# A change to a kernel

A Trainium2 kernel in raw Bass. Each change is traced through the code before it is run; then its result is given, and at the end why.

## The inputs

The reference program's inputs, by name, type and shape:

~~~text
x: float32 [384, 1024]
src: int32 [6528]
dst: int32 [6528]
edge_type_5: int32 [6528]
L0_gnn_edge_type_weights: float32 [4]
L0_gnn_wq: float32 [1024, 1024]
L0_gnn_bq: float32 [1024]
L0_gnn_wk: float32 [1024, 1024]
L0_gnn_bk: float32 [1024]
L0_gnn_wv: float32 [1024, 1024]
L0_gnn_bv: float32 [1024]
L0_gnn_wiq: float32 [1024, 1024]
L0_gnn_biq: float32 [1024]
L0_gnn_wik: float32 [1024, 1024]
L0_gnn_bik: float32 [1024]
L0_gnn_wiv: float32 [1024, 1024]
L0_gnn_biv: float32 [1024]
L0_gnn_wo: float32 [1024, 1024]
L0_gnn_bo: float32 [1024]
~~~

## The kernel

This version passes the check below. Parts that the changes do not touch are left out, as marked.

~~~python
from contextlib import ExitStack
import numpy as np
import concourse.bass as bass
from concourse import mybir
F32 = mybir.dt.float32
F32R = mybir.dt.float32r
F16 = mybir.dt.float16
BF16 = mybir.dt.bfloat16
I32 = mybir.dt.int32
ALU = mybir.AluOpType
ACT = mybir.ActivationFunctionType
P = 128
N = 384
F = 1024
H = 16
D = F // H
NT = N // P
KT = F // P
PAIRS = H // 2
E = 6528
ET = E // P
EG = 4
GROUPS = -(-ET // EG)
DST_ROW = 64
NW = 3 + 3 + 1
SLABS = NW * KT
HALF = 512
GS = F // HALF
KS = KT // GS
RAW = 3
RING = 4
AHEAD = RING - 1
EPS = 1e-5
LOW = -3.0e38
SCALE = 1.0 / float(np.sqrt(D))
UNWRITTEN = -1.0
# ... lines 37 to 43 stand in the diff
UNIT_ORDER = [0, 6, 1, 7, 2, 8, 3, 9, 4, 10, 5, 11, 12]
assert 2 * CHAIN == NT + ET and LATE == 6 * EG and sorted(UNIT_ORDER) == list(range(GROUPS))
LO_ALL = QK0 + TILES_AHEAD + 3
def tiles_of(group):
    return range(group * EG, min((group + 1) * EG, ET))
def gat_kernel(nc, slabs, x, edge_cols, edge_rows, edge_weights, biases, bo, out):
    with ExitStack() as ctx:
        def sb(name, shape, dt):
            return ctx.enter_context(nc.sbuf_tensor(name, shape, dt))
        def sem(name):
            return ctx.enter_context(nc.semaphore(name))
        x_sb = sb("x_sb", [P, NT, F], F32)
# ... lines 56 to 62 left out
        raw = sb("raw", [P, RAW, F], F32)
        w_hi = sb("w_hi", [P, RING, F], F32R)
        w_lo = sb("w_lo", [P, RING, F], F32R)
# ... lines 66 to 71 left out
        pt_hi = sb("pt_hi", [P, NT, N], F32R)
        pt_lo = sb("pt_lo", [P, NT, N], F32R)
        work2 = sb("work2", [P, NT * N + N], F32)
        bias = sb("bias", [P, 6 * KT], F32)
        cols_i = sb("cols_i", [P, 3, ET], I32)
        cols = sb("cols", [P, 2, ET], F32)
        rows_i = sb("rows_i", [ET, 2, P], I32)
        rows = sb("rows", [ET, 2, P], F32)
        key_row = sb("key_row", [ET, P], F32)
# ... lines 81 to 83 left out
        key_dump = sb("key_dump", [P, ET], F32)
        live = sb("live", [P, ET], F32)
        cell = sb("cell", [P, ET], I32)
        dump = sb("dump", [P, ET], F32)
        self_cell = sb("self_cell", [P, NT], I32)
        type3 = sb("type3", [P, ET], I32)
        cls_e = sb("cls_e", [P, ET], I32)
        value = sb("value", [P, ET], F32)
        value_part = sb("value_part", [P, 2, ET], F32)
        iota = sb("iota", [P, N], F16)
        above = sb("above", [P, P], F16)
        ident = sb("ident", [P, P], F32)
        ew = sb("ew", [P, 4], F32)
# ... lines 97 to 103 stand in the diff
        neg_max = sb("neg_max", [P, 2, 2 * NT], F32)
        row_sum = sb("row_sum", [P, 2, 2 * NT], F32)
        row_inv = sb("row_inv", [P, 2, 2 * NT], F32)
        y = x_sb
        mask = work[:, 0:NT * N].rearrange("p (t n) -> p t n", n=N)
        half_sum = work[:, NT * N:(NT + 1) * N]
        bo_sb = work2[:, 0:F]
        head_out = work2[:, NT * N:(NT + 1) * N]
        probs = [[prob[:, 0], prob[:, 1]],
# ... lines 113 to 117 left out
        def key_copy(pos):
            first, n = [(work2, 0), (work2, 4), (work2, 8), (work, 0), (work, 4), (work, 8), (prob, 19), (prob, 23),
                        (prob, 3), (prob, 7), (prob, 11), (prob, 15), (prob, 0)][pos], len(tiles_of(UNIT_ORDER[pos])) * P
            flat = prob[:, :, :, :].rearrange("p a t n -> p (a t n)") if first[0] is prob else first[0]
            return flat[:, first[1] * P:first[1] * P + n]
        def cell_rows(c):
            return cells[c][0:N * N, :].rearrange("(t p n) a -> p t (n a)", p=P, n=N)
        bank = [ctx.enter_context(nc.psum_tensor(f"bank{i}", [P, HALF], F32)) for i in range(8)]
# ... lines 126 to 140 stand in the diff
        const_step, iota_ok, above_ok = sem("const_step"), sem("iota_ok"), sem("above_ok")
        dump_ok, ident_ok, fill_ok = sem("dump_ok"), sem("ident_ok"), sem("fill_ok")
        edge_step, rows_ok, key_row_ok, keys_out, later_ok, value_ok = (
            sem("edge_step"), sem("rows_ok"), sem("key_row_ok"), sem("keys_out"), sem("later_ok"), sem("value_ok"))
        keys_in = [sem(f"keys_in{i}") for i in range(GROUPS)]
        value_step, live_ok, cell_ok = sem("value_step"), sem("live_ok"), sem("cell_ok")
        filled = sem("filled")
        scattered = [sem(f"scattered{c}") for c in range(2)]
# ... lines 149 to 156 stand in the diff
        slab_hi, slab_lo, slab_lo_dve, slab_used = sem("slab_hi"), sem("slab_lo"), sem("slab_lo_dve"), sem("slab_used")
        tile_hi, tile_lo = sem("tile_hi"), sem("tile_lo")
        v2_done, v2_hi, v2_lo = sem("v2_done"), sem("v2_hi"), sem("v2_lo")
        score_done, masked = sem("score_done"), sem("masked")
        exp_done, inv_ok, prob_ok = sem("exp_done"), sem("inv_ok"), sem("prob_ok")
        pt_done, pt_hi_ok, pt_lo_ok = sem("pt_done"), sem("pt_hi_ok"), sem("pt_lo_ok")
        head_done, half_ok, head_sum, head_hi, head_lo = (
            sem("head_done"), sem("half_ok"), sem("head_sum"), sem("head_hi"), sem("head_lo"))
        y_ok, out_done, out_ok, stored = sem("y_ok"), sem("out_done"), sem("out_ok"), sem("stored")
# ... lines 166 to 195 left out
        def chunk_at(j, n, x):
            return 6 * j + 2 * n + x
# ... lines 198 to 202 left out
        assert [s for j in range(PAIRS) for part in slabs_of_step(j) for s in part] == list(
            range(QK0 + TILES_AHEAD + AHEAD, SLABS))
        @block.sync
        def _(sp_eng):
            for t in range(NT):
                for b in range(2):
                    half = slice(b * HALF, (b + 1) * HALF)
                    sp_eng.dma_start(x_sb[:, t, half], x[t * P:(t + 1) * P, half]).then_inc(x_in[t][b], 16)
            def load_keys(pos):
                unit = UNIT_ORDER[pos]
                part = key_rows[0:1, unit * EG * P:(unit * EG + len(tiles_of(unit))) * P]
                sp_eng.dma_start(key_copy(pos), part.to_broadcast([P, len(tiles_of(unit)) * P])).then_inc(
                    keys_in[pos], 16)
            for s in range(SLABS):
                if s >= RAW:
# ... lines 218 to 243 stand in the diff
                    for t in range(NT):
                        sp_eng.dma_start(y[:, t, :], x[t * P:(t + 1) * P, :]).then_inc(y_in, 16)
                    sp_eng.dma_start(bo_sb, bo.rearrange("(a n) -> a n", a=1).to_broadcast([P, F])).then_inc(y_in, 16)
            for i, (_, n, cols_out, _) in enumerate(out_pieces):
                sp_eng.wait_ge(out_ok, i + 1)
                sp_eng.dma_start(out[n * P:(n + 1) * P, cols_out], y[:, n, cols_out]).then_inc(stored, 16)
            sp_eng.wait_ge(stored, 16 * len(out_pieces))
        @block.gpsimd
        def _(pool):
# ... lines 253 to 255 left out
            nc.gpsimd.memset(ident[:], 0.0).then_inc(const_step, 1)
            nc.gpsimd.memset(minus_half[:], -0.5).then_inc(const_step, 1)
            nc.gpsimd.iota(dump[:], pattern=[[0, ET]], base=N * N, channel_multiplier=1,
# ... lines 259 to 263 left out
            nc.gpsimd.affine_select(out=above[:], in_=above[:], compare_op=ALU.is_gt, fill=0.0,
                                    base=0, pattern=[[1, P]], channel_multiplier=-1).then_inc(above_ok, 1)
            nc.gpsimd.affine_select(out=ident[:], in_=ident[:], compare_op=ALU.not_equal, fill=1.0,
                                    base=0, pattern=[[-1, P]], channel_multiplier=1).then_inc(ident_ok, 1)
# ... lines 268 to 276 stand in the diff
                nc.gpsimd.tensor_tensor(lo, raw[:, s % RAW, :], hi.bitcast(F32), ALU.subtract).then_inc(slab_lo, 1)
            def pair_lo_part(pair):
# ... lines 279 to 290 stand in the diff
                    pool.wait_ge(value_ok, 1)
                    pool.wait_ge(dump_ok, 1 + NT)
                else:
                    pool.wait_ge(scattered[c], 16 * i)
                if c == 0 and i < NT:
                    nc.gpsimd.indirect_dma_start(
                        out=cells[0][:, :], out_offset=bass.IndirectOffsetOnAxis(ap=self_cell[:, i:i + 1], axis=0),
                        in_=sp[:, 1, 3:4], in_offset=None).then_inc(scattered[0], 16)
# ... lines 299 to 330 left out
        def _(act):
            def split_hi(s):
                act.wait_ge(slab_in[s % RAW], 16 * (s // RAW + 1))
                wait_split_place(act, s)
                nc.scalar.activation(split_place(s)[0], raw[:, s % RAW, :], ACT.Copy).then_inc(slab_hi, 1)
            def tile_hi_part(t):
                hi, _, b, psum = tile_place(t)
                act.wait_ge(slab_used, slab_of(t) + 1)
                nc.scalar.activation(hi, psum[:, 0:N], ACT.Identity, bias=bias[:, b:b + 1]).then_inc(tile_hi, 1)
            def first_slab_hi(b):
                half = slice(b * HALF, (b + 1) * HALF)
                act.wait_ge(slab_in[0], 16)
# ... lines 343 to 352 stand in the diff
                act.wait_ge(shift_ok, t + 1)
                part = slice(0, F) if t < NT - 1 else slice(0, HALF)
                nc.scalar.activation(x_sb[:, t, part], x_sb[:, t, part], ACT.Relu, scale=rstd[:, t:t + 1],
                                     bias=shift[:, t:t + 1]).then_inc(h_ok, 1)
            for k in range(KT):
                act.wait_ge(h_turned, k + 1)
                nc.scalar.activation(a_hi[:, k, :], h_bank[k][:, 0:N], ACT.Copy).then_inc(h_hi, 1)
                if k == 1:
                    first_slab_hi(1)
                if k == 4:
# ... lines 363 to 373 stand in the diff
                elif s < Q0:
                    g, k = (s - VV0) // KS, (s - VV0) % KS
                    if k == KS - 1:
                        for t in range(NT):
# ... lines 378 to 381 left out
                            pairs = PAIRS // GS
                            nc.scalar.activation(
                                v2[:, t, g * pairs:(g + 1) * pairs, 0:4:3, :],
                                v2_bank[g][t][:, :].rearrange("p (a b d) -> p a b d", b=2, d=D),
                                ACT.Copy).then_inc(v2_hi, 1)
                else:
                    tile_hi_part(s - KT)
            def pair_hi_part(pair):
                act.wait_ge(head_sum, 2 * pair + 2)
                nc.scalar.activation(a_hi[:, pair, :], head_out, ACT.Copy).then_inc(head_hi, 1)
            def exp_part(j, n):
                for x in range(2):
                    c = 2 * n + x
                    act.wait_ge(masked, chunk_at(j, n, x) + 1)
                    nc.scalar.activation(probs[j % 2][x][:, n, :], probs[j % 2][x][:, n, :], ACT.Exp, scale=-1.0,
                                         bias=neg_max[:, j % 2, c:c + 1],
# ... lines 398 to 404 stand in the diff
                b = BIV + h // 2
                nc.scalar.activation(half_sum[own, :], head_bank[other, 0:N], ACT.Identity,
                                     bias=bias[own, b:b + 1]).then_inc(half_ok, 1)
            for j in range(PAIRS + 1):
                first, second = slabs_of_step(j) if j < PAIRS else ((), ())
                h = 2 * (j - 1)
                if j >= 2:
                    half_part(h - 1)
                if j < PAIRS:
# ... lines 414 to 440 stand in the diff
            pair_hi_part(PAIRS - 1)
# ... lines 442 to 454 stand in the diff
                nc.vector.tensor_scalar(cls_e[:], type3[:], 3, None, ALU.bitwise_and).then_inc(edge_step, 1)
# ... lines 456 to 466 stand in the diff
                                               op0=ALU.mult, op1=ALU.mult).then_inc(shift_ok, 1)
            def edge_unit_later(pos):
                tiles = tiles_of(UNIT_ORDER[pos])
                dve.wait_ge(keys_in[pos], 16)
                dve.wait_ge(above_ok, 1)
                for i, t in enumerate(tiles):
                    turn = pos * EG + i
                    if turn >= 2:
                        dve.wait_ge(later_ok, turn - 1)
                    nc.vector.scalar_tensor_tensor(
                        junk[:, turn % 2, :], key_copy(pos)[:, i * P:(i + 1) * P], key[:, t:t + 1], above[:],
                        op0=ALU.is_equal, op1=ALU.mult, accum_out=later[:, t:t + 1]).then_inc(later_ok, 1)
            def edge_unit_cells(pos):
                tiles = tiles_of(UNIT_ORDER[pos])
                a, b = tiles[0], tiles[-1] + 1
                dve.wait_ge(later_ok, min(pos * EG + EG, ET))
                nc.vector.scalar_tensor_tensor(live[:, a:b], later[:, a:b], 0.0, key_dump[:, a:b],
                                               op0=ALU.is_equal, op1=ALU.mult).then_inc(live_ok, 1)
                dve.wait_ge(live_ok, pos + 1)
                nc.vector.tensor_tensor(cell[:, a:b], live[:, a:b], dump[:, a:b], ALU.add).then_inc(cell_ok, 1)
            def edge_unit(pos):
                edge_unit_later(pos)
                edge_unit_cells(pos)
            def edge_values():
                dve.wait_ge(sp_ln, 1)
                dve.wait_ge(sp_step, 2)
                nc.vector.tensor_tensor(sp[:, 0, :], sp[:, 3, :], sp[:, 4, :], ALU.add).then_inc(sp_step, 1)
                dve.wait_ge(sp_step, 3)
                nc.vector.tensor_scalar(sp[:, 1, :], sp[:, 0, :], 1.0 / SCALE, None, ALU.mult).then_inc(sp_ok, 1)
                dve.wait_ge(sp_ok, 1)
                nc.vector.tensor_scalar(value_part[:, 0, :], cls_e[:], 0.0, sp[:, 1, 0:1], ALU.is_equal,
                                        ALU.mult).then_inc(value_step, 1)
                for c in range(1, 4):
                    last, into = value_part[:, (c - 1) % 2, :], value if c == 3 else value_part[:, c % 2, :]
                    dve.wait_ge(value_step, 2 * c - 1)
                    nc.vector.tensor_scalar(live[:], cls_e[:], float(c), sp[:, 1, c:c + 1], ALU.is_equal,
                                            ALU.mult).then_inc(value_step, 1)
                    dve.wait_ge(value_step, 2 * c)
                    nc.vector.tensor_tensor(into[:, :], live[:], last, ALU.add).then_inc(
                        value_step if c < 3 else value_ok, 1)
                dve.wait_ge(value_ok, 1)
            for t in range(NT):
                for b in range(2):
                    dve.wait_ge(x_in[t][b], 16)
                    nc.vector.bn_stats(stats[:, t, b, :], x_sb[:, t, b * HALF:(b + 1) * HALF]).then_inc(stats_step, 1)
                    if t >= 1 and b == 0:
# ... lines 513 to 520 stand in the diff
            nc.vector.tensor_scalar(h_last, h_last, rstd[:, NT - 1:NT], shift[:, NT - 1:NT], ALU.mult,
# ... lines 522 to 527 stand in the diff
                nc.vector.scalar_tensor_tensor(lo, psum[:, 0:N], bias[:, b:b + 1], hi.bitcast(F32),
                                               op0=ALU.add, op1=ALU.subtract).then_inc(tile_lo, 1)
            def pair_lo_part(pair):
                dve.wait_ge(head_hi, pair + 1)
                nc.vector.tensor_tensor(a_lo[:, pair, :], head_out, a_hi[:, pair, :].bitcast(F32),
                                        ALU.subtract).then_inc(head_lo, 1)
            def split_lo(s):
                dve.wait_ge(slab_hi, s + 1)
                hi, lo = split_place(s)
                nc.vector.tensor_tensor(lo, raw[:, s % RAW, :], hi.bitcast(F32), ALU.subtract).then_inc(slab_lo_dve, 1)
            def build_mask():
                dve.wait_ge(mask_in, 32)
                nc.vector.scalar_tensor_tensor(mask_part, mask_late, 0.0, mask, op0=ALU.is_lt,
                                               op1=ALU.mult).then_inc(mask_step, 1)
                dve.wait_ge(mask_step, 1)
                nc.vector.scalar_tensor_tensor(mask, mask_late, 0.0, mask_part, op0=ALU.max,
                                               op1=ALU.add).then_inc(mask_ok, 1)
            for k in range(KT):
# ... lines 546 to 565 stand in the diff
                            pairs = slice(g * PAIRS // GS, (g + 1) * PAIRS // GS)
                            nc.vector.tensor_tensor(
                                v2[:, t, pairs, 1:3, :], v2_bank[g][t][:, :].rearrange("p (a b d) -> p a b d", b=2, d=D),
                                v2[:, t, pairs, 0:4:3, :].bitcast(F32), ALU.subtract).then_inc(v2_lo, 1)
# ... lines 570 to 573 left out
            def max_part(j, n):
                for x in range(2):
                    c, at = 2 * n + x, chunk_at(j, n, x)
                    dve.wait_ge(score_done, at + 1)
                    if at == 0:
                        dve.wait_ge(mask_ok, 1)
                    if at == 6:
                        dve.wait_ge(y_ok, NT)
                    nc.vector.tensor_tensor_reduce(
                        out=probs[j % 2][x][:, n, :], in0=score_bank[c % 4][:, 0:N], in1=mask[:, n, :], scale=-SCALE,
                        scalar=3.4e38, op0=ALU.add, op1=ALU.min,
                        accum_out=neg_max[:, j % 2, c:c + 1]).then_inc(masked, 1)
            def inv_part(j, n):
                for x in range(2):
                    c = 2 * n + x
                    dve.wait_ge(exp_done, chunk_at(j, n, x) + 1)
# ... lines 590 to 596 stand in the diff
                dve.wait_ge(half_ok, h + 1)
                if h >= 2:
                    dve.wait_ge(head_lo, h // 2)
                nc.vector.tensor_tensor(head_out[own, :], head_bank[own, 0:N], half_sum[own, :],
                                        ALU.add).then_inc(head_sum, 1)
            def y_part(t):
                dve.wait_ge(y_in, 16 * (NT + 1))
                nc.vector.tensor_tensor(y[:, t, :], y[:, t, :], bo_sb, ALU.add).then_inc(y_ok, 1)
            for j in range(PAIRS + 1):
# ... lines 606 to 643 stand in the diff
            pair_lo_part(PAIRS - 1)
            dve.wait_ge(y_ok, NT)
            for i, (_, n, cols_out, psum) in enumerate(out_pieces):
                dve.wait_ge(out_done, i + 1)
                nc.vector.tensor_tensor(y[:, n, cols_out], psum, y[:, n, cols_out], ALU.add).then_inc(out_ok, 1)
        @block.tensor
        def _(pe):
# ... lines 651 to 661 left out
            def tile(t, a_h, a_l, ks=range(KT)):
# ... lines 663 to 672 left out
                for k in ks:
                    c = slice(k * P, (k + 1) * P)
                    mm = products(psum[:, 0:N], (hi[:, c], lo[:, c]), (a_h[:, k, :], a_l[:, k, :]), k == 0,
                                  k == KT - 1, k + 1 if t == 0 else 0)
                if k == KT - 1:
                    mm.then_inc(slab_used, 1)
            def moving(s, base, a_h, a_l, banks, done):
                hi, lo = split_slab(s)
                g, part = (s - base) // KS, (s - base) % KS
                for n in range(NT):
                    m = slice(n * P, (n + 1) * P)
                    for b in range(GS):
                        k, c = part * GS + b, slice(b * HALF, (b + 1) * HALF)
                        mm = products(banks[g][n][:, :], (a_h[:, k, m], a_l[:, k, m]), (hi[:, c], lo[:, c]),
                                      k == 0, k == KT - 1)
                    if n == NT - 1:
                        mm.then_inc(slab_used, 1)
                    elif part == KS - 1:
                        mm.then_inc(done, 1)
            def warm(n):
                for _ in range(n):
                    nc.tensor.matmul(tile_bank[0][:, 0:N], above[:], iota[:], start=True, stop=True)
            def turn_h(k, t):
# ... lines 696 to 702 stand in the diff
            pe.wait_ge(ident_ok, 1)
            for t in range(NT):
                pe.wait_ge(h_ok, t + 1)
                for k in range(KT - 1):
                    if t == NT - 1 and k == HALF // P:
                        pe.wait_ge(h_last_ok, 1)
                    turn_h(k, t)
                warm(WARM[t + 1])
# ... lines 711 to 724 left out
            def pair_tile(t, ks=range(KT)):
                if t % 2 == 0:
                    tile(t, b_hi, b_lo, ks)
                else:
                    tile(t, c_hi, c_lo, ks)
            def scores(j, n):
                turn, m = j % 2, slice(n * P, (n + 1) * P)
                if n == 0:
                    pe.wait_ge(tile_lo, 3 * KT + 2 * j + 2)
                for x in range(2):
                    at = chunk_at(j, n, x)
                    if n == 0 and j >= 1:
                        pe.wait_ge(masked, at - 1)
                    elif n == NT - 1:
                        pe.wait_ge(masked, at - 3)
                for p, (q, k) in enumerate(((q2_hi, k2_hi), (q2_hi, k2_lo), (q2_lo, k2_hi))):
                    for x in range(2):
                        own, _ = rows_of(x)
                        mm = nc.tensor.matmul(score_bank[(2 * n + x) % 4][:, 0:N], q[own, turn, m], k[own, turn, :],
# ... lines 744 to 759 stand in the diff
                    pe.wait_ge(head_sum, h)
                else:
                    pe.wait_ge(tile_lo, 3 * KT + 4)
                for m in range(NT):
                    pe.wait_ge(pt_lo_ok, h * NT + m + 1)
                    w = v2[:, m, pair, 2 * (h % 2):2 * (h % 2) + 2, :]
                    nc.tensor.matmul(head_bank[:, 0:N], w, pt_hi[:, m, :], start=(m == 0), stop=False)
                    mm = nc.tensor.matmul(head_bank[:, 0:N], w, pt_lo[:, m, :], start=False, stop=(m == NT - 1))
                mm.then_inc(head_done, 1)
            def out_part(piece, ks):
                g, n, cols_out, psum = out_pieces[piece]
                m = slice(n * P, (n + 1) * P)
                for k in ks:
                    s, b = O0 + g * KS + k // GS, k % GS
                    pe.wait_ge(head_lo, k + 1)
                    hi, lo = split_slab(s)
                    start = b * HALF - g * HALF
                    c = slice(cols_out.start + start, cols_out.stop + start)
                    mm = products(psum, (a_hi[:, k, m], a_lo[:, k, m]), (hi[:, c], lo[:, c]),
                                  k == 0, k == KT - 1)
                if k == KT - 1:
                    mm.then_inc(out_done, 1)
# ... lines 782 to 850 stand in the diff
    import concourse.bacc as bacc
    from concourse.bass_utils import run_bass_kernel_spmd
    def stay(w):
        return np.asarray(w).reshape(KT, P, KT, P).transpose(0, 3, 2, 1).reshape(KT, P, F)
    def move(w):
        return np.asarray(w).reshape(GS, HALF, KS, GS, P).transpose(0, 2, 4, 3, 1).reshape(KT, P, F)
    second = np.stack([stay(L0_gnn_wiq), stay(L0_gnn_wik)], axis=1).reshape(2 * KT, P, F)
    slabs = np.concatenate([stay(L0_gnn_wv), move(L0_gnn_wiv), stay(L0_gnn_wq), stay(L0_gnn_wk), second,
                            move(L0_gnn_wo)])
    edges = [np.asarray(a).reshape(ET, P) for a in (src, dst, edge_type_5)]
    rows = np.zeros((P, P), edges[0].dtype)
    rows[0:ET], rows[DST_ROW:DST_ROW + ET] = edges[0], edges[1]
# ... lines 863 to 876 left out
~~~

## The check

Each version is built for the chip and then run in the instruction-level simulator with its race detector on. The run must end, and the outputs must be finite and agree with the reference within bounds. A version can fail by a data race, a semaphore race, a deadlock, NaN or inf, wrong values, a read of memory that it has not written, or a refusal by the build. The simulator fills memory that was never written with NaN and refuses most reads of bytes that still belong to an earlier tile.

## Change 1, to the kernel above

~~~diff
--- before.py
+++ after.py
@@ -37,7 +37,7 @@
 assert SCALE == 0.125 and H * D == F and ET * P == E
 V0, VV0, Q0, K0, QK0, O0 = 0, KT, 2 * KT, 3 * KT, 4 * KT, 6 * KT
 BQ, BK, BV, BIQ, BIK, BIV = (n * KT for n in range(6))
-WARM = [8, 3, 3, 2]
+WARM = [18, 4, 3, 2]
 TILES_AHEAD = 3
 CHAIN = (NT + ET) // 2
 LATE = CHAIN - NT
@@ -97,7 +97,6 @@
         sp = sb("sp", [P, 5, 4], F32)
         stats = sb("stats", [P, NT, 2, 6], F32)
         mean_var = sb("mean_var", [P, NT, 2], F32)
-        var_eps = sb("var_eps", [P, NT], F32)
         minus_half = sb("minus_half", [P, NT], F32)
         rstd = sb("rstd", [P, NT], F32)
         shift = sb("shift", [P, NT], F32)
@@ -126,15 +125,15 @@
         h_bank = [bank[5], bank[4], bank[7], bank[6], bank[0], bank[1], bank[2], bank[5]]
         tile_bank = bank[3:5]
         v2_bank = [bank[5:8], bank[0:3]]
-        score_bank = [bank[0], bank[1], bank[2], bank[7]]
-        pt_bank = bank[5:7]
+        score_bank = [bank[0], bank[1], bank[7], bank[2]]
+        pt_bank = bank[5:8]
         pair_bank = bank[3]
         head_bank = bank[4]
         cut = HALF + HALF // 2
         out_pieces = [(0, n, slice(0, HALF), bank[b][:, :]) for n, b in enumerate((3, 2, 0))]
         out_pieces += [(1, n, slice(HALF, F), bank[b][:, :]) for n, b in enumerate((1, 7))]
         out_pieces += [(1, 2, slice(HALF, cut), bank[5][:, 0:cut - HALF]), (1, 2, slice(cut, F), bank[6][:, 0:F - cut])]
-        edges_in, small_in, y_in = sem("edges_in"), sem("small_in"), sem("y_in")
+        edges_in, rows_in, small_in, y_in = sem("edges_in"), sem("rows_in"), sem("small_in"), sem("y_in")
         ew_in = sem("ew_in")
         x_in = [[sem(f"x_in{t}_{b}") for b in range(2)] for t in range(NT)]
         slab_in = [sem(f"slab_in{r}") for r in range(RAW)]
@@ -149,8 +148,8 @@
         mask_in = sem("mask_in")
         sp_step, sp_in, sp_exp, sp_ln, sp_ok = sem("sp_step"), sem("sp_in"), sem("sp_exp"), sem("sp_ln"), sem("sp_ok")
         mask_step, mask_ok = sem("mask_step"), sem("mask_ok")
-        stats_step, stats_agg, var_ok, rstd_ok, shift_ok, h_ok = (
-            sem("stats_step"), sem("stats_agg"), sem("var_ok"), sem("rstd_ok"), sem("shift_ok"), sem("h_ok"))
+        stats_step, stats_agg, rstd_ok, shift_ok, h_ok = (
+            sem("stats_step"), sem("stats_agg"), sem("rstd_ok"), sem("shift_ok"), sem("h_ok"))
         h_step, h_last_ok = sem("h_step"), sem("h_last_ok")
         h_turned, h_hi, h_lo = sem("h_turned"), sem("h_hi"), sem("h_lo")
         half_hi, half_lo = sem("half_hi"), sem("half_lo")
@@ -218,26 +217,21 @@
                     wait_lo(sp_eng, s - RAW)
                 sp_eng.dma_start(raw[:, s % RAW, :], slabs[s]).then_inc(slab_in[s % RAW], 16)
                 if s == 0:
+                    for i in range(2):
+                        sp_eng.dma_start(rows_i[:, i, :], edge_rows[i * DST_ROW:i * DST_ROW + ET, :]).then_inc(rows_in, 16)
                     sp_eng.dma_start(cols_i[:], edge_cols).then_inc(edges_in, 16)
-                    for i in range(2):
-                        sp_eng.dma_start(rows_i[:, i, :], edge_rows[i * DST_ROW:i * DST_ROW + ET, :]).then_inc(edges_in, 16)
                 if s == 2:
                     for c in range(2):
                         sp_eng.wait_ge(fill_ok, c + 1)
                         sp_eng.dma_start(cell_rows(c), prob[:, c]).then_inc(filled, 16)
-                if s == 3:
                     sp_eng.wait_ge(key_row_ok, 1)
                     sp_eng.dma_start(key_rows[0, :].rearrange("(t e) -> t e", e=P), key_row[:]).then_inc(keys_out, 16)
-                    sp_eng.wait_ge(keys_out, 16)
-                    for pos in range(2):
-                        load_keys(pos)
-                if 4 <= s < 6:
-                    for pos in (2 * s - 6, 2 * s - 5):
-                        load_keys(pos)
-                if 6 <= s < 13:
-                    if s == 6:
+                if 3 <= s < 3 + GROUPS:
+                    if s == 3:
+                        sp_eng.wait_ge(keys_out, 16)
+                    elif s == 9:
                         sp_eng.wait_ge(filled, 32)
-                    load_keys(s)
+                    load_keys(s - 3)
                 if s == Q0 + 2:
                     sp_eng.wait_ge(h_turned, KT)
                     sp_eng.wait_ge(later_ok, 3 * EG)
@@ -268,9 +262,15 @@
             for c in range(2):
                 nc.gpsimd.memset(prob[:, c], (LOW, UNWRITTEN)[c]).then_inc(fill_ok, 1)
             for t in range(NT):
-                pool.wait_ge(var_ok, t + 1)
-                nc.gpsimd.tensor_tensor(rstd[:, t:t + 1], var_eps[:, t:t + 1], minus_half[:, 0:1],
-                                        ALU.pow).then_inc(rstd_ok, 1)
+                pool.wait_ge(stats_agg, t + 1)
+                nc.gpsimd.scalar_tensor_tensor(rstd[:, t:t + 1], mean_var[:, t, 1:2], EPS, minus_half[:, 0:1],
+                                               op0=ALU.add, op1=ALU.pow).then_inc(rstd_ok, 1)
+            pool.wait_ge(rows_in, 32)
+            nc.gpsimd.tensor_copy(rows[:], rows_i[:]).then_inc(rows_ok, 1)
+            pool.wait_ge(rows_ok, 1)
+            nc.gpsimd.tensor_scalar(key_row[:], rows[:, 0, :], float(N), 0.0, ALU.mult, ALU.add).then_inc(rows_ok, 1)
+            pool.wait_ge(rows_ok, 2)
+            nc.gpsimd.tensor_tensor(key_row[:], key_row[:], rows[:, 1, :], ALU.add).then_inc(key_row_ok, 1)
             def split_lo(s):
                 pool.wait_ge(slab_hi, s + 1)
                 hi, lo = split_place(s)
@@ -279,12 +279,10 @@
                 pool.wait_ge(head_hi, pair + 1)
                 nc.gpsimd.tensor_tensor(a_lo[:, pair, :], head_out, a_hi[:, pair, :].bitcast(F32),
                                         ALU.subtract).then_inc(head_lo, 1)
-            pool.wait_ge(h_last_ok, 1)
-            for b in range(2):
-                half = slice(b * HALF, (b + 1) * HALF)
-                pool.wait_ge((half_hi, slab_hi)[b], 1)
-                nc.gpsimd.tensor_tensor(w_lo[:, 0, half], raw[:, 0, half], w_hi[:, 0, half].bitcast(F32),
-                                        ALU.subtract).then_inc((half_lo, slab_lo)[b], 1)
+            half = slice(HALF, F)
+            pool.wait_ge(slab_hi, 1)
+            nc.gpsimd.tensor_tensor(w_lo[:, 0, half], raw[:, 0, half], w_hi[:, 0, half].bitcast(F32),
+                                    ALU.subtract).then_inc(slab_lo, 1)
             def scatter(i, c):
                 if i == 0:
                     pool.wait_ge(filled, 32)
@@ -343,10 +341,6 @@
                 nc.scalar.activation(w_hi[:, 0, half], raw[:, 0, half], ACT.Copy).then_inc((half_hi, slab_hi)[b], 1)
             act.dma_start(ew[:], edge_weights.rearrange("(a n) -> a n", a=1).to_broadcast([P, 4])).then_inc(ew_in, 16)
             act.dma_start(bias[:], biases).then_inc(small_in, 16)
-            act.wait_ge(sp_in, 1)
-            nc.scalar.activation(sp[:, 2, :], sp[:, 1, :], ACT.Exp).then_inc(sp_exp, 1)
-            act.wait_ge(sp_exp, 1)
-            nc.scalar.activation(sp[:, 3, :], sp[:, 2, :], ACT.Ln, bias=1.0).then_inc(sp_ln, 1)
             for t in range(NT):
                 if t == NT - 1:
                     first_slab_hi(0)
@@ -363,11 +357,16 @@
                     split_hi(1)
             for s in range(2, AHEAD):
                 split_hi(s)
+            act.wait_ge(sp_in, 1)
+            nc.scalar.activation(sp[:, 2, :], sp[:, 1, :], ACT.Exp).then_inc(sp_exp, 1)
             act.wait_ge(small_in, 16)
             for s in range(QK0 + TILES_AHEAD):
                 split_hi(s + AHEAD)
                 if s < VV0:
                     tile_hi_part(s)
+                    if s == 0:
+                        act.wait_ge(sp_exp, 1)
+                        nc.scalar.activation(sp[:, 3, :], sp[:, 2, :], ACT.Ln, bias=1.0).then_inc(sp_ln, 1)
                     if s == 2:
                         act.wait_ge(sp_ln, 1)
                         nc.scalar.activation(sp[:, 2, 0:3], minus_half[:], ACT.Exp).then_inc(sp_exp, 1)
@@ -398,7 +397,7 @@
                                          accum_out=row_sum[:, j % 2, c:c + 1]).then_inc(exp_done, 1)
             def pt_hi_part(h, m):
                 act.wait_ge(pt_done, h * NT + m + 1)
-                nc.scalar.activation(pt_hi[:, m, :], pt_bank[(h * NT + m) % 2][:, 0:N], ACT.Copy).then_inc(pt_hi_ok, 1)
+                nc.scalar.activation(pt_hi[:, m, :], pt_bank[m][:, 0:N], ACT.Copy).then_inc(pt_hi_ok, 1)
             def half_part(h):
                 own, other = rows_of(h)
                 act.wait_ge(head_done, h + 1)
@@ -414,27 +413,24 @@
                     exp_part(j, 0)
                 if j >= 2:
                     pair_hi_part(j - 2)
-                if j >= 1:
-                    pt_hi_part(h, 0)
-                    pt_hi_part(h, 1)
                 if j < PAIRS:
                     exp_part(j, 1)
+                if j >= 1:
+                    for m in range(NT):
+                        pt_hi_part(h, m)
                 for s in first:
                     split_hi(s)
-                if j >= 1:
-                    pt_hi_part(h, 2)
                 if j < PAIRS - 1:
                     tile_hi_part(3 * KT + 3 + 2 * j)
+                if j >= 1:
+                    half_part(h)
                 if j < PAIRS:
                     exp_part(j, 2)
                 if j >= 1:
-                    half_part(h)
-                    pt_hi_part(h + 1, 0)
-                    pt_hi_part(h + 1, 1)
+                    for m in range(NT):
+                        pt_hi_part(h + 1, m)
                 for s in second:
                     split_hi(s)
-                if j >= 1:
-                    pt_hi_part(h + 1, 2)
                 if j < PAIRS - 2:
                     tile_hi_part(3 * KT + 4 + 2 * j)
             half_part(H - 1)
@@ -442,13 +438,9 @@
         @block.vector
         def _(dve):
             def edge_keys():
-                dve.wait_ge(edges_in, 48)
-                nc.vector.tensor_copy(rows[:], rows_i[:]).then_inc(rows_ok, 1)
+                dve.wait_ge(edges_in, 16)
                 nc.vector.tensor_copy(cols[:], cols_i[:, 0:2, :]).then_inc(edge_step, 1)
                 nc.vector.tensor_scalar(type3[:], cols_i[:, 2, :], 3, None, ALU.add).then_inc(edge_step, 1)
-                dve.wait_ge(rows_ok, 1)
-                nc.vector.scalar_tensor_tensor(key_row[:], rows[:, 0, :], float(N), rows[:, 1, :],
-                                               op0=ALU.mult, op1=ALU.add).then_inc(key_row_ok, 1)
                 dve.wait_ge(edge_step, 2)
                 nc.vector.scalar_tensor_tensor(key[:], cols[:, 0, :], float(N), cols[:, 1, :],
                                                op0=ALU.mult, op1=ALU.add).then_inc(edge_step, 1)
@@ -456,11 +448,12 @@
                 dve.wait_ge(dump_ok, 1)
                 dve.wait_ge(edge_step, 4)
                 nc.vector.tensor_tensor(key_dump[:], key[:], dump[:], ALU.subtract).then_inc(edge_step, 1)
-            dve.wait_ge(ew_in, 16)
-            nc.vector.tensor_scalar(sp[:, 0, :], ew[:], -1.0, None, ALU.mult).then_inc(sp_step, 1)
-            nc.vector.tensor_scalar(sp[:, 4, :], ew[:], 0.0, None, ALU.max).then_inc(sp_step, 1)
-            dve.wait_ge(sp_step, 1)
-            nc.vector.tensor_tensor(sp[:, 1, :], sp[:, 0, :], ew[:], ALU.min).then_inc(sp_in, 1)
+            def edge_sign():
+                dve.wait_ge(ew_in, 16)
+                nc.vector.tensor_scalar(sp[:, 0, :], ew[:], -1.0, None, ALU.mult).then_inc(sp_step, 1)
+                nc.vector.tensor_scalar(sp[:, 4, :], ew[:], 0.0, None, ALU.max).then_inc(sp_step, 1)
+                dve.wait_ge(sp_step, 1)
+                nc.vector.tensor_tensor(sp[:, 1, :], sp[:, 0, :], ew[:], ALU.min).then_inc(sp_in, 1)
             def shift_part(t):
                 dve.wait_ge(rstd_ok, t + 1)
                 nc.vector.scalar_tensor_tensor(shift[:, t:t + 1], mean_var[:, t, 0:1], -1.0, rstd[:, t:t + 1],
@@ -513,8 +506,6 @@
                         shift_part(t - 1)
                 dve.wait_ge(stats_step, 2 * (t + 1))
                 nc.vector.bn_aggr(mean_var[:, t, :], stats[:, t, :, :]).then_inc(stats_agg, 1)
-                dve.wait_ge(stats_agg, t + 1)
-                nc.vector.tensor_scalar(var_eps[:, t:t + 1], mean_var[:, t, 1:2], EPS, None, ALU.add).then_inc(var_ok, 1)
             shift_part(NT - 1)
             h_last = x_sb[:, NT - 1, HALF:F]
             dve.wait_ge(shift_ok, NT)
@@ -522,6 +513,10 @@
                                     ALU.add).then_inc(h_step, 1)
             dve.wait_ge(h_step, 1)
             nc.vector.tensor_scalar(h_last, h_last, 0.0, None, ALU.max).then_inc(h_last_ok, 1)
+            half = slice(0, HALF)
+            dve.wait_ge(half_hi, 1)
+            nc.vector.tensor_tensor(w_lo[:, 0, half], raw[:, 0, half], w_hi[:, 0, half].bitcast(F32),
+                                    ALU.subtract).then_inc(half_lo, 1)
             def tile_lo_part(t):
                 hi, lo, b, psum = tile_place(t)
                 dve.wait_ge(tile_hi, t + 1)
@@ -546,20 +541,22 @@
                 dve.wait_ge(h_hi, k + 1)
                 nc.vector.tensor_tensor(a_lo[:, k, :], h_bank[k][:, 0:N], a_hi[:, k, :].bitcast(F32),
                                         ALU.subtract).then_inc(h_lo, 1)
-            edge_keys()
-            edge_values()
+            edge_sign()
             for s in range(2, AHEAD):
                 split_lo(s)
-            edge_unit(0)
             for s in range(QK0 + TILES_AHEAD):
-                if s + 1 < GROUPS:
-                    edge_unit(s + 1)
                 if lo_by_vector(s + AHEAD):
                     split_lo(s + AHEAD)
                 if s < VV0:
                     tile_lo_part(s)
+                    if s == 0:
+                        edge_keys()
+                        edge_values()
+                    edge_unit(s)
                 elif s < Q0:
                     g, k = (s - VV0) // KS, (s - VV0) % KS
+                    if s < GROUPS:
+                        edge_unit(s)
                     if k == KS - 1:
                         for t in range(NT):
                             dve.wait_ge(v2_hi, g * NT + t + 1)
@@ -590,7 +587,7 @@
                     nc.vector.reciprocal(row_inv[:, j % 2, c:c + 1], row_sum[:, j % 2, c:c + 1]).then_inc(inv_ok, 1)
             def pt_lo_part(h, m):
                 dve.wait_ge(pt_hi_ok, h * NT + m + 1)
-                nc.vector.tensor_tensor(pt_lo[:, m, :], pt_bank[(h * NT + m) % 2][:, 0:N], pt_hi[:, m, :].bitcast(F32),
+                nc.vector.tensor_tensor(pt_lo[:, m, :], pt_bank[m][:, 0:N], pt_hi[:, m, :].bitcast(F32),
                                         ALU.subtract).then_inc(pt_lo_ok, 1)
             def head_part(h):
                 own, _ = rows_of(h)
@@ -606,38 +603,34 @@
                 h = 2 * (j - 1)
                 if j < PAIRS:
                     max_part(j, 0)
+                    max_part(j, 1)
+                if j == 0:
+                    y_part(0)
                 if j >= 2:
                     head_part(h - 1)
                 if j < PAIRS:
-                    max_part(j, 1)
-                    if j == 0:
-                        y_part(0)
                     inv_part(j, 0)
-                    if j == 0:
-                        y_part(1)
+                if j == 0:
+                    y_part(1)
                 if j == PAIRS:
                     pair_lo_part(PAIRS - 2)
-                if j >= 1:
-                    pt_lo_part(h, 0)
-                    pt_lo_part(h, 1)
                 if j < PAIRS:
                     inv_part(j, 1)
-                    if j == 0:
-                        y_part(2)
-                if j >= 1:
-                    pt_lo_part(h, 2)
+                if j == 0:
+                    y_part(2)
+                if j >= 1:
+                    for m in range(NT):
+                        pt_lo_part(h, m)
                 if j < PAIRS - 1:
                     tile_lo_part(3 * KT + 3 + 2 * j)
+                if j >= 1:
+                    head_part(h)
                 if j < PAIRS:
                     max_part(j, 2)
-                if j >= 1:
-                    head_part(h)
-                    pt_lo_part(h + 1, 0)
-                    pt_lo_part(h + 1, 1)
-                if j < PAIRS:
                     inv_part(j, 2)
                 if j >= 1:
-                    pt_lo_part(h + 1, 2)
+                    for m in range(NT):
+                        pt_lo_part(h + 1, m)
                 if j < PAIRS - 2:
                     tile_lo_part(3 * KT + 4 + 2 * j)
             head_part(H - 1)
@@ -696,7 +689,6 @@
                 mm = nc.tensor.transpose(h_bank[k][:, t * P:(t + 1) * P], x_sb[:, t, k * P:(k + 1) * P], ident[:])
                 if t == NT - 1:
                     mm.then_inc(h_turned, 1)
-            pe.wait_ge(x_in[0][0], 16)
             pe.wait_ge(iota_ok, 1)
             pe.wait_ge(above_ok, 1)
             warm(WARM[0])
@@ -744,16 +736,15 @@
                                               start=(p == 0), stop=(p == 2))
                         if p == 2:
                             mm.then_inc(score_done, 1)
-            def turn_probs(h, m):
-                i = h * NT + m
-                if m == 0:
-                    pe.wait_ge(prob_ok, chunk_at(h // 2, NT - 1, h % 2) + 1)
-                if i >= 2:
-                    pe.wait_ge(pt_lo_ok, i - 1)
-                for n in range(NT):
-                    mm = nc.tensor.transpose(pt_bank[i % 2][:, n * P:(n + 1) * P],
-                                             probs[h // 2 % 2][h % 2][:, n, m * P:(m + 1) * P], ident[:])
-                mm.then_inc(pt_done, 1)
+            def turn_probs(h):
+                pe.wait_ge(prob_ok, chunk_at(h // 2, NT - 1, h % 2) + 1)
+                for m in range(NT):
+                    if m == NT - 1 and h % 2 == 0 and h // 2 + 1 < PAIRS:
+                        pe.wait_ge(masked, chunk_at(h // 2 + 1, 1, 0) + 1)
+                    for n in range(NT):
+                        mm = nc.tensor.transpose(pt_bank[m][:, n * P:(n + 1) * P],
+                                                 probs[h // 2 % 2][h % 2][:, n, m * P:(m + 1) * P], ident[:])
+                    mm.then_inc(pt_done, 1)
             def heads_values(h):
                 pair = h // 2
                 if h >= 1:
@@ -782,69 +773,59 @@
             pe.wait_ge(v2_lo, GS * NT)
             for t in range(TILES_AHEAD):
                 pair_tile(3 * KT + t)
-            halves = (range(0, KT // 2), range(KT // 2, KT))
             def filler(j, at):
                 if j < PAIRS - 1 and at < 2:
-                    pair_tile(3 * KT + 3 + 2 * j, halves[at])
+                    pair_tile(3 * KT + 3 + 2 * j, (range(0, 3), range(3, KT))[at])
                 elif j < PAIRS - 2:
-                    pair_tile(3 * KT + 4 + 2 * j, halves[at - 2])
+                    pair_tile(3 * KT + 4 + 2 * j)
                 elif j == PAIRS - 2:
-                    if at == 2:
-                        pe.wait_ge(tile_lo, 5 * KT)
-                    out_part(0, range(2 * (at - 2), 2 * (at - 2) + 2))
+                    pe.wait_ge(tile_lo, 5 * KT)
+                    out_part(0, range(0, 4))
+                elif j == PAIRS - 1 and at == 0:
+                    out_part(0, range(4, 5))
+                elif j == PAIRS - 1 and at == 1:
+                    pe.wait_ge(masked, chunk_at(j, 1, 1) + 1)
+                    out_part(1, range(0, 5))
                 elif j == PAIRS - 1:
-                    if at == 0:
-                        out_part(0, range(4, 5))
-                    elif at == 1:
-                        pe.wait_ge(masked, chunk_at(j, 1, 0) + 1)
-                        out_part(1, range(0, 5))
-                    elif at == 2:
-                        out_part(0, range(5, 6))
-                        pe.wait_ge(masked, chunk_at(j, 2, 0) + 1)
-                        out_part(2, range(0, 3))
-                    else:
-                        out_part(2, range(3, 6))
-                        out_part(1, range(5, 6))
+                    for n in range(2):
+                        out_part(n, range(5, 6))
+                    pe.wait_ge(masked, chunk_at(j, 2, 0) + 1)
+                    out_part(2, range(0, 2))
                 elif at == 0:
-                    out_part(3, range(0, 3))
+                    out_part(2, range(2, 4))
                 elif at == 1:
-                    out_part(3, range(3, 6))
-                elif at == 2:
-                    out_part(4, range(0, 4))
+                    out_part(2, range(4, 6))
+                    pe.wait_ge(masked, chunk_at(PAIRS - 1, 2, 1) + 1)
+                    out_part(3, range(0, 2))
                 else:
-                    out_part(4, range(4, 6))
-                    for n in range(NT):
-                        out_part(n, [KT - 2])
+                    out_part(3, range(2, 6))
             for j in range(PAIRS + 1):
                 h = 2 * (j - 1)
                 if j < PAIRS:
                     scores(j, 0)
                     scores(j, 1)
-                if j >= 1:
-                    turn_probs(h, 0)
-                    turn_probs(h, 1)
                 filler(j, 0)
                 if j >= 1:
-                    turn_probs(h, 2)
+                    turn_probs(h)
                 filler(j, 1)
+                if j >= 1:
+                    heads_values(h)
                 if j < PAIRS:
                     scores(j, 2)
                 if j >= 1:
-                    heads_values(h)
-                    turn_probs(h + 1, 0)
-                    turn_probs(h + 1, 1)
+                    turn_probs(h + 1)
                 filler(j, 2)
                 if j >= 1:
-                    turn_probs(h + 1, 2)
-                filler(j, 3)
-                if j >= 1:
                     heads_values(h + 1)
-            for piece in (3, 4):
+            early = range(NT + 1)
+            for piece in early:
                 out_part(piece, [KT - 2])
-            out_part(NT + 2, range(0, KT - 1))
-            out_part(NT + 3, range(0, KT - 1))
-            for piece in range(len(out_pieces)):
+            out_part(NT + 1, range(0, 2))
+            for piece in early:
                 out_part(piece, [KT - 1])
+            out_part(NT + 1, range(2, KT))
+            out_part(NT + 2, range(0, KT))
+            out_part(NT + 3, range(0, KT))
 def kernel(x, src, dst, edge_type_5, L0_gnn_edge_type_weights, L0_gnn_wq, L0_gnn_bq, L0_gnn_wk, L0_gnn_bk,
            L0_gnn_wv, L0_gnn_bv, L0_gnn_wiq, L0_gnn_biq, L0_gnn_wik, L0_gnn_bik, L0_gnn_wiv, L0_gnn_biv,
            L0_gnn_wo, L0_gnn_bo):
~~~

### Trace

1. Hunks in order.
- WARM counts; `var_eps` and `var_ok` go.
- `score_bank` becomes banks 0, 1, 7, 2; `pt_bank` becomes banks 5, 6, 7; `rows_in` is added.
- SP queue: rows load first; `key_row` is stored at s == 2; keys load one unit per slab from s == 3.
- Pool: `rstd` from `mean_var` in one instruction; `rows` and `key_row` move here; only the second half of slab 0's low part stays.
- ACT: softplus moves later; `pt_hi_part` uses bank m; the pair loop is reordered.
- DVE: `edge_keys` shrinks, `edge_sign` is added, slab 0's first low half arrives, `edge_unit(s)` runs one per step, the pair loop is reordered.
- PE: the x wait goes; `turn_probs(h)` does all three m; fillers and out pieces are rescheduled.

2. `rstd`. Pool waits `stats_agg >= t+1`, then forms (var + EPS) pow -0.5 from SBUF operands, so the absence of PSUM access on Pool is no obstacle. DVE's `shift_part(t-1)` waits `rstd_ok`, and Pool needs only `stats_agg` t for it, already issued before bn_stats(t, 0). For t = 0, 1, 2 there is no cycle. No printed use of `var_eps` or `var_ok` remains.

3. `key_row`. Both row DMAs add 16 to `rows_in`, and the wait is for the full 32. The copy gives `rows_ok` 1, the multiply gives 2, and the in-place add waits 2. The Trainium skill's GPSIMD page asks for a semaphore between dependent Pool instructions across cores; each one has it. Values stay below 384*384 = 147456, exact in fp32. `edges_in` drops to one DMA and its wait to 16, which agrees.

4. Could SP block itself at s == 2? Slab 2 is issued before the waits on `fill_ok` and `key_row_ok`. `key_row` needs `rows_in` (issued at s == 0) and `stats_agg` 3, whose x loads precede the loop. `keys_out` is waited at s == 3, before the first key load. No circle.

5. Key copies. Position p loads at s = p + 3, for p = 0..12. Position 6 is the first in `prob`, at s = 9, where `filled >= 32` is waited. DVE's `edge_unit(s)` needs position s, hence SP past `wait_lo(s)`, a split that tile s needs anyway. Units 0..7 run under `s < VV0` and 8..12 under `s < GROUPS`: thirteen. The y load at s = 18 waits `later_ok` 12, reached by units 0, 1, 2, the ones in `work2`.

6. Softplus. `edge_sign` gives `sp_in` before DVE's split 2. ACT waits it after its own split 2, so neither needs the other. `Ln` follows `tile_hi_part(0)`; DVE waits `sp_ln` only after `tile_lo_part(0)`. The later overwrite of `sp[:, 0]` has `sp_ln` behind it, which reaches back through `sp_exp` and `sp_in` to the min that read it. The ACT overwrite of `sp[:, 2]` at s == 2 waits `sp_ln`.

7. Slab 0's low halves. DVE now reads `raw[:, 0, 0:512]` and increments `half_lo`; Pool reads the other half and increments `slab_lo`. Formerly both were on Pool, so `slab_lo` 1 stood behind `half_lo`. Question: what orders the slab 3 DMA into `raw[:, 0]` after DVE's read? SP calls `wait_lo(sp_eng, 0)`, whose body is left out. `key_row_ok` does not help: it reaches only `stats_agg` 3. Pool's `slab_hi` 1 does not help either: ACT's second half needs `h_turned` 2, and PE turns k = 0..3 before `h_last_ok`. If `wait_lo` for slab 0 took only `slab_lo`, this would be a race; if it takes `half_lo` too, it is ordered. This stays open. For PE's first tile the matching wait is also in left-out lines, although `half_lo` exists as a separate signal.

8. Is the moved half itself live? DVE waits `half_hi`, which ACT gives before its `shift_ok` 3 wait; the DVE instruction stands after `h_last_ok` and before the `h_lo` loop. No cycle.

9. Score banks. Chunks c = 0..5 use banks 0, 1, 7, 2, 0, 1. scores(j, 0) waits `masked` 6j-1 and 6j, which covers every chunk of j-1. scores(j, 2) waits 6j+1 and 6j+2, covering chunks 0 and 1. Bank 7 also takes `pt_bank[2]`. Going from pt to score, `heads_values(h-1)` waited its three `pt_lo_ok` values before scores(j, 1). Going from score to pt, turn_probs(2(j-1)) at m == 2 waits `masked` for chunk (j, 1, 0), which is c = 2, bank 7. At j = 8 that wait is skipped; filler(7, 1) waited chunk (7, 1, 1), which is later.

10. `turn_probs` lost `pt_lo_ok`. turn_probs(h+1) follows heads_values(h), and turn_probs(h) follows heads_values(h-1); each waits every `pt_lo_ok` of its head, which in turn follows `pt_hi_ok`. ACT's rewrite of `pt_hi` waits `pt_done`, behind the matmuls that read it, since by the Trainium skill's TensorE page matmuls complete in program order. This covers h = 7 and h = 15 alike; before h = 0 there is no earlier head to wait for.

11. Circular waits in step j, middle trip j = 4, h = 6.
- DVE does max(4,0), max(4,1), head_part(5), inv 0, inv 1, pt_lo(6), tile 35, head_part(6), max(4,2), inv 2, pt_lo(7).
- ACT does half(5), exp 0, pair_hi(2), exp 1, pt_hi(6), split, tile 35, half(6), exp 2, pt_hi(7).
- PE does scores 0 and 1, half a tile, turns(6), the rest, heads(6), scores 2, turns(7), tile 36, heads(7).
- exp 1 needs pair_hi(2), hence head_part(5), hence half(5) and `head_done` 6 from the previous step. half(6) needs heads(6), which precedes scores 2.

Every wait points backwards. Pool's visible producers on ACT keep their relative order: exp 0, pair_hi, exp 1, first split, exp 2, second split.

12. At j = 8, DVE does head_part(13), `pair_lo_part(6)`, then head_part(14), which needs `head_lo` 7. That holds.

13. Out pieces, k ranges.
- Piece 0: 0-3, 4, 5, 6, 7. Piece 1: 0-4, 5, 6, 7.
- Piece 2: 0-1, 2-3, 4-5, 6, 7. Piece 3: 0-1, 2-5, 6, 7.
- Piece 4: 0-1, 2-7. Pieces 5 and 6: 0-7.

Each k occurs once, in order, and `out_done` comes as 0, 1, ..., 6. Bank 3 waits `tile_lo` 40. Bank 2 waits chunk (7,1,1), bank 0 chunk (7,2,0), bank 1 chunk (7,2,1). Banks 7, 5 and 6 follow heads_values(15). k = 5 in step 7 needs `head_lo` 6, pair 5, whose high part is in ACT step 7 ahead of half(12). No stall is visible. Each bank has one open group, so no start clears another's bits.

14. Pair tiles. range(0, 3) and range(3, 8) cover k 0..7; tiles 27+2j for j ≤ 6 and 28+2j for j ≤ 5 reach 39. The overwrite of q for turn j % 2 comes from filler(j, 2), after scores(j, 2).

15. Weighing. Everything printed closes except step 7's reuse of `raw[:, 0]`, which rests on left-out `wait_lo`; a data race there is the main way to fail. The riskiest new access otherwise is the bank 7 transpose, closed by `pe.wait_ge(masked, chunk_at(h // 2 + 1, 1, 0) + 1)`. The forecast is a pass, with the first low half of slab 0 as the reservation.

Verdict before the run: it passes the check (chance of passing: 66 in 100).

### Result

The version was refused by the build.

~~~text
ValueError: I-230: Engine Pool is invalid for TensorScalarPtr instruction. Must be DVE. A scalar_tensor_tensor runs only on the Vector engine (DVE), and the compiler refuses the program. Use nc.vector.scalar_tensor_tensor
  line 856, in kernel: gat_kernel(nc, *args, out)
  line 245, in gat_kernel: @block.gpsimd
  line 266, in _: nc.gpsimd.scalar_tensor_tensor(rstd[:, t:t + 1], mean_var[:, t, 1:2], EPS, minus_half[:, 0:1],
~~~

## Trying a fix

The build refuses line 266: `nc.gpsimd.scalar_tensor_tensor` becomes a TensorScalarPtr instruction on Pool, and the message allows that only on DVE. Change 1 set it off by folding the `var_eps` add and the pow into one instruction on Pool. Step 2 of the trace checked the waits and the absence of PSUM operands, but not whether the engine has the instruction. A repair has to form `mean_var[:, t, 1:2] + EPS` and raise it to -0.5 before `rstd_ok` is incremented. It can stay on Pool, as the change intends: a `tensor_scalar` add, then the earlier `tensor_tensor` pow. The pow reads what the add wrote, so it needs its own semaphore; counting both on `rstd_ok` would release `shift_part` early. No other printed `scalar_tensor_tensor` is issued by Pool.

~~~diff
--- before.py
+++ after.py
@@ -149,6 +149,6 @@
         sp_step, sp_in, sp_exp, sp_ln, sp_ok = sem("sp_step"), sem("sp_in"), sem("sp_exp"), sem("sp_ln"), sem("sp_ok")
         mask_step, mask_ok = sem("mask_step"), sem("mask_ok")
-        stats_step, stats_agg, rstd_ok, shift_ok, h_ok = (
-            sem("stats_step"), sem("stats_agg"), sem("rstd_ok"), sem("shift_ok"), sem("h_ok"))
+        stats_step, stats_agg, var_ok, rstd_ok, shift_ok, h_ok = (
+            sem("stats_step"), sem("stats_agg"), sem("var_ok"), sem("rstd_ok"), sem("shift_ok"), sem("h_ok"))
         h_step, h_last_ok = sem("h_step"), sem("h_last_ok")
         h_turned, h_hi, h_lo = sem("h_turned"), sem("h_hi"), sem("h_lo")
@@ -264,6 +264,9 @@
             for t in range(NT):
                 pool.wait_ge(stats_agg, t + 1)
-                nc.gpsimd.scalar_tensor_tensor(rstd[:, t:t + 1], mean_var[:, t, 1:2], EPS, minus_half[:, 0:1],
-                                               op0=ALU.add, op1=ALU.pow).then_inc(rstd_ok, 1)
+                nc.gpsimd.tensor_scalar(rstd[:, t:t + 1], mean_var[:, t, 1:2], EPS, 0.0, ALU.add,
+                                        ALU.add).then_inc(var_ok, 1)
+                pool.wait_ge(var_ok, t + 1)
+                nc.gpsimd.tensor_tensor(rstd[:, t:t + 1], rstd[:, t:t + 1], minus_half[:, 0:1],
+                                        ALU.pow).then_inc(rstd_ok, 1)
             pool.wait_ge(rows_in, 32)
             nc.gpsimd.tensor_copy(rows[:], rows_i[:]).then_inc(rows_ok, 1)
~~~

The add uses the two-immediate form that `key_row` also uses on Pool, and the pow is the instruction of the passing kernel. `var_ok` reaches t + 1 before each pow, and `rstd_ok` still rises once per tile, so `shift_part` sees the final value. One semaphore returns and no tile is added. The build stopped before the later lines, so a refusal of a Pool `tensor_scalar`, or a race on `raw[:, 0]` left open in step 7, may still show. Chance of passing: 72 in 100.

The patched version failed with a data race.

~~~text
RaceCondition: Single-core race (core 0)
WRITE(raw) without proper synchronization with prior op READ(raw) which is DVE instruction #15, but this WRITE is only synchronized with DVE instructions through #12. The current op is SDMA packets on HWDGE queue of SP (qSPDynamicHW) engines 0,1,2,3,4,5,6,7,8,9,10,11,12,13,14,15 (#15 on engine 0).
Prior Instruction I-1232 : DVE TensorTensor wait:S[half_hi]>=1 out=[dt.float32r@w_lo_set:[[4096, 128], [1, 512]]] in=[dt.float32@raw_set:[[3072, 128], [1, 512]], dt.float32@w_hi_set:[[4096, 128], [1, 512]]] op=AluOpType.subtract  update:S[half_lo]++1
Current Instruction I-71 :  SP DMACopy wait:S[slab_lo]>=1 out=[dt.float32@raw_set:[[3072, 128], [1, 1024]]] in=[dt.float32@in_slabs_set+393216:[[1024, 128], [1, 1024]]] queue=qSPDynamicHW mode=Copy oob_is_err=True cce_op=AluOpType.bypass single_packet=False ant_dge_precooked=True  update:S[slab_in0]+=16
~~~

### A second try, on top of the first

The first fault is gone: the version now builds, and a race that the refusal hid shows. Step 7 of the trace left it open. I-1232 is DVE's subtract for the first half of slab 0, which reads `raw[:, 0, 0:512]` and increments `half_lo`. I-71 is the slab 3 load into `raw[:, 0]`, and its wait is `slab_lo >= 1` alone. Before change 1 both halves were subtracted on Pool, so `slab_lo` 1 stood behind the first half too. Now Pool supplies only the second half, and SP is ordered with DVE through #12 while the read is #15. A repair has to put `half_lo` 1 ahead of the slab 3 load. A wait on SP does this and keeps the first half on DVE. It belongs beside `wait_lo(sp_eng, s - RAW)`, since only the load at s == RAW reuses that slab's buffer directly.

~~~diff
--- before.py
+++ after.py
@@ -215,4 +215,6 @@
             for s in range(SLABS):
                 if s >= RAW:
+                    if s == RAW:
+                        sp_eng.wait_ge(half_lo, 1)
                     wait_lo(sp_eng, s - RAW)
                 sp_eng.dma_start(raw[:, s % RAW, :], slabs[s]).then_inc(slab_in[s % RAW], 16)
~~~

`half_lo` has one printed increment, on the very subtract that reads the buffer, so the load of slab 3 comes after that read, and later loads follow on the SP queue. No circle arises: the subtract needs `half_hi` and `h_last_ok`, which rest on the x loads, slab 0 and Pool's `rstd`, all issued or reachable before s == 3. What may remain is another race further on in the reordered pair loop, or a left-out wait that leaned on Pool's old order. Chance of passing: 80 in 100.

The patched version passed the check.

The run confirms both repairs together on the simulator; the patched version was not run on a chip. The patch cures both faults. It gives up the single-instruction `rstd`, though add and power stay on Pool; the add could return to DVE. The first forecast's "the pow is the instruction of the passing kernel" is inexact: its first operand is now `rstd[:, t:t + 1]`, formerly `var_eps[:, t:t + 1]`.

## Why change 1 failed

The first rule comes from the build's message: a `scalar_tensor_tensor` builds only on the Vector engine. No order of events matters to it. The kernel before the change kept to it by adding `EPS` on DVE and leaving Pool one `tensor_tensor`.

The second rule concerns reuse of a buffer: a load may overwrite it only after every reader, and a count given by one engine covers a read that another engine does only if the first engine has waited, directly or through others, for that read. Before the change one Pool queue did both subtracts of slab 0, so the count of the second covered the first.

On a chip. The build refuses this version, so no program exists and nothing reaches a chip.

The trace in hindsight. Step 2 went wrong. It judged the new `nc.gpsimd.scalar_tensor_tensor` by its memory ("SBUF operands") and its waits, and assumed without checking that Pool accepts the operation. Step 15 inherited the error: it said that everything printed closes except the reuse of `raw[:, 0]`, named a data race as the main way to fail, and forecast a pass.

The printed code gave a warning. Every other printed `scalar_tensor_tensor` is on `nc.vector`. When the same change moves `key_row` to Pool, it replaces DVE's single `scalar_tensor_tensor` with a Pool `tensor_scalar` and a Pool `tensor_tensor`. Step 3 followed that split and did not ask why it was made. The code thus pointed at the rule, though only the message states it.

Step 7 asked the right question, what orders slab 3's DMA after DVE's read, and ruled out the two indirect paths. The first try's run answered it: nothing did. The reservation was a second real fault, which the refusal had hidden, and the forecast of a pass gave it too little weight. The patched version has the wait on `half_lo`, and its pass agrees with the waits and ranges counted in steps 5, 9, 13 and 14.

To carry over. When a change moves or fuses work onto Pool, check for each new instruction that the operation exists on that engine, apart from its memory and its waits; a `scalar_tensor_tensor` builds only on the Vector engine. A neighbouring move that splits the same operation in two is a reason to ask. When one of two reads of a buffer moves to another engine, check that whatever refills the buffer is ordered after both, by waits of its own or through a chain of them.
